# A change to a kernel

A Trainium2 kernel in raw Bass. Each change is traced through the code before it is run; then its result is given, and at the end why.

## The inputs

From the reference program:

~~~python
kernel_name = 'mk_xattn_ffn_d2_seqx_r4_353de1'
~~~

The reference program's inputs, by name, type and shape:

~~~text
x: float32 [8, 256, 512]
ctx_2048: float32 [8, 256, 512]
L0_xattn_theta_w: float32 [128, 256]
L0_xattn_theta_b: float32 [128]
L0_xattn_phi_w: float32 [128, 256]
L0_xattn_phi_b: float32 [128]
L0_xattn_g_w: float32 [128, 256]
L0_xattn_g_b: float32 [128]
L0_xattn_ln_gamma: float32 [128, 512]
L0_xattn_ln_beta: float32 [128, 512]
L0_xattn_out_w: float32 [256, 128]
L0_xattn_out_b: float32 [256]
L0_ffn_w_gating: float32 [2, 512, 2048]
L0_ffn_w_linear: float32 [2048, 512]
L1_xattn_gamma: float32 []
L1_ffn_gate_w: float32 [8, 512]
L1_ffn_gate_b: float32 [8]
L1_ffn_bias: float32 [8]
L1_ffn_w1: float32 [8, 352, 512]
L1_ffn_b1: float32 [8, 352]
L1_ffn_w2: float32 [8, 512, 352]
L1_ffn_b2: float32 [8, 512]
~~~

## The kernel

This version passes the check below. Parts that the changes do not touch are left out, as marked.

~~~python
from contextlib import ExitStack
import concourse.bass as bass
from concourse import mybir
F32 = mybir.dt.float32
BF16 = mybir.dt.bfloat16
F8 = mybir.dt.float8e4
U32 = mybir.dt.uint32
ALU = mybir.AluOpType
ACT = mybir.ActivationFunctionType
AX = mybir.AxisListType
P = 128
EPS = 1e-5
# ... lines 13 to 16 left out
def wait(eng, sem, value):
    if isinstance(value, int) and value <= 0:
        return
    eng.wait_ge(sem, value)
def wait_apart(eng, *counts):
    for sem, value in counts:
        wait(eng, sem, value)
    eng.nop(nofuse=True)
def latent_attention(nc, X, ident_b, ones_f, mean_f, neg_half, x_in, ctx_in, w, load_ffn, fill, B, S, D, L):
# ... lines 26 to 29 left out
    with st:
        def sb(name, shape, dt=F32):
            return st.enter_context(nc.sbuf_tensor("l0_" + name, shape, dt))
        def ps(name, shape, dt=F32):
            return st.enter_context(nc.psum_tensor("l0_" + name, shape, dt))
        def sem(name):
            spent.append(st.enter_context(nc.semaphore("l0_" + name)))
            return spent[-1]
# ... lines 38 to 67 left out
        R = [ps(f"r{k}", [P, 512]) for k in range(2)]
# ... lines 69 to 87 left out
        def steps(eng, step):
            step(0, 0, 0, True, False, False, True)
            step(1, 1, 0, True, True, False, True)
            with eng.Fori(1, B // 2 - 1) as pair:
# ... lines 92 to 254 left out
        def scale_and_shift(eng, i):
            eng.wait_ge(norm_in, 32)
            eng.wait_ge(t1_ok, i - 1)
            eng.tensor_tensor(txb[:, :], txb[:, :], gamma[:, :], ALU.mult).then_inc(gam_ok, 1)
            eng.wait_ge(gam_ok, i - 1)
            eng.tensor_tensor(txb[:, :], txb[:, :], beta[:, :], ALU.add).then_inc(bet_ok, 1)
        @block.vector
        def _(dve):
            dve.memset(ones_b[:, :], 1.0).then_inc(ones_ok, 1)
            def statistics(i):
# ... lines 265 to 273 left out
                dve.tensor_scalar(veps[:, :], mv[:, :, 1], EPS, None, ALU.add).then_inc(veps_ok, 1)
            def normal_rows(i):
# ... lines 276 to 278 left out
                for c in range(DC):
                    dve.tensor_scalar(xln[:, c, :], X[:, bass.ds(i * DC + c, 1), :], mv[:, c, 0:1], rstd[:, c:c + 1],
                                      ALU.subtract, ALU.mult).then_inc(ln_ok, 1)
# ... lines 282 to 293 left out
            def low_part(i, n, high, low):
                dve.wait_ge(high_ok, 2 * i + 1 + n)
                dve.scalar_tensor_tensor(out=low[:, :], in0=R[n][:, :], scalar=bias[:, n:n + 1], in1=high[:, :],
                                         op0=ALU.add, op1=ALU.subtract).then_inc(low_ok, 1)
            def step(i, par, half, now, back, back2, more):
# ... lines 299 to 301 left out
                if back2:
# ... lines 303 to 305 left out
                    dve.tensor_tensor(dev[:, 1:2], dev[:, 0:1], dev[:, 0:1], ALU.mult).then_inc(dev_ok, 1)
                    dve.wait_ge(dev_ok, 3 * i - 4)
                    dve.tensor_tensor(dev[:, 1:2], dev[:, 1:2], tmv[:, 1:2], ALU.add).then_inc(dev_ok, 1)
                if now:
                    low_part(i, 1, phi_h, phi_l)
                if back2:
                    dve.wait_ge(var_ps, i - 1)
                    dve.tensor_scalar(dev[:, 0:1], SM[:, 1:2], EPS, None, ALU.add).then_inc(var_ok, 1)
                if now and more:
                    statistics(i + 1)
                if back2:
                    dve.wait_ge(trs_ok, i - 1)
                    dve.tensor_scalar(txb[:, :], txb[:, :], SM[:, 0:1], trs[:, :], ALU.subtract, ALU.mult).then_inc(t1_ok, 1)
# ... lines 319 to 332 left out
                if back:
                    dve.wait_ge(r0_ok, i)
                    dve.tensor_tensor(sr[:, :], SM[:, :], r0[:, :], ALU.mult).then_inc(sr_ok, 1)
                    dve.wait_ge(sr_ok, i)
                    dve.scalar_tensor_tensor(out=rs[:, :], in0=sr[:, :], scalar=2.0, in1=r0[:, :],
                                             op0=ALU.subtract, op1=ALU.mult).then_inc(recip_ok, 1)
# ... lines 339 to 341 left out
                    dve.scalar_tensor_tensor(out=tx[:, :], in0=PV[:, :], scalar=-1.0, in1=rs[:, :],
                                             op0=ALU.mult, op1=ALU.mult).then_inc(tx_ok, 1)
                if now and more:
                    low_x(i + 1, 1 - par)
                if back2:
                    for o in range(2):
# ... lines 348 to 350 left out
                        dve.scalar_tensor_tensor(out=xo, in0=A[o][:, :], scalar=bias[:, 3 + o:4 + o], in1=xo,
                                                 op0=ALU.add, op1=ALU.add).then_inc(res_ok, 1)
# ... lines 353 to 359 left out
        def _(pool):
# ... lines 361 to 367 left out
            def step(i, par, half, now, back, back2, more):
                if back:
                    pool.wait_ge(exp_ok, TC * i)
                    wait(pool, sum_ps, i - 1)
                    pool.tensor_tensor(psa[:, :], pt[:, 0, :], pt[:, 1, :], ALU.add).then_inc(half_sum, 1)
                    pool.tensor_tensor(psb[:, :], pt[:, 2, :], pt[:, 3, :], ALU.add).then_inc(half_sum, 1)
                    pool.wait_ge(half_sum, 2 * i)
                    pool.tensor_tensor(psa[:, :], psa[:, :], psb[:, :], ALU.add).then_inc(row_sum, 1)
# ... lines 376 to 382 left out
                if now:
# ... lines 384 to 386 left out
                    pool.tensor_tensor(xi, xi, ctxb[par][:, :, :], ALU.add).then_inc(ctx_added, 1)
# ... lines 388 to 398 left out
def gated_ffn(nc, spent, X, ident_b, neg_half, wg8, wl8, w8_ok, fill, fill_spare, F, ctx_in, ident_f, EW, w1, w2, w2b, D, HID, NT):
# ... lines 400 to 402 left out
    NG = NT // G
    TOK = G * P
    st = ExitStack()
    with st:
        def sb(name, shape, dt=F32):
            return st.enter_context(nc.sbuf_tensor("f0_" + name, shape, dt))
        def ps(name, shape, dt=F32):
            return st.enter_context(nc.psum_tensor("f0_" + name, shape, dt))
        def sem(name):
            return st.enter_context(nc.semaphore("f0_" + name))
# ... lines 413 to 456 left out
        def groups(eng, group, first=None):
# ... lines 458 to 548 left out
        def _(dve):
# ... lines 550 to 552 left out
            def aggregate(g):
# ... lines 554 to 557 left out
                dve.tensor_scalar(veps[:, :], mv[:, :, 1], EPS, None, ALU.add).then_inc(veps_ok, 1)
            def normal_rows(g, rows):
                dve.wait_ge(rstd_ok, g + 1)
                wait(dve, xb_ok, g)
                for r in rows:
                    dve.tensor_scalar(x8[:, r, :], X[:, bass.ds(g * G + r, 1), :], mv[:, r, 0:1], rstd[:, r:r + 1],
                                      ALU.subtract, ALU.mult, saturate=False).then_inc(x8_ok, 1)
# ... lines 565 to 585 left out
            def group(g, more):
                wait(dve, y_ps, g * G)
                for m in range(HC):
# ... lines 589 to 592 left out
                    dve.tensor_tensor(prod[m % 2][:, :], gate[m % 2][:, :], up[m % 2][:, :], ALU.mult).then_inc(prod_ok, 1)
# ... lines 594 to 636 left out
        def _(pool):
# ... lines 638 to 641 left out
            def group(g, more):
# ... lines 643 to 652 left out
                for r in range(G):
                    pool.wait_ge(y_ok, g * G + r + 1)
                    xr = X[:, bass.ds(g * G + r, 1), :]
                    pool.tensor_tensor(xr, xr, y[r % 2][:, :], ALU.add).then_inc(res_ok, 1)
            groups(pool, group, power)
class FirstUnit:
    def __init__(self, nc, st, D, DH):
        HU, TC = P // DH, D // P
        def sb(name, shape, dt=F32):
            return st.enter_context(nc.sbuf_tensor("h_" + name, shape, dt))
        def sem(name):
            return st.enter_context(nc.semaphore("h_" + name))
# ... lines 665 to 686 left out
    def statistics(self, dve, X, u):
# ... lines 688 to 692 left out
        dve.tensor_scalar(self.veps[:, :], self.mv[:, 1:2], EPS, None, ALU.add).then_inc(self.veps_ok, 1)
    def queries(self, dve, X, u):
        dve.wait_ge(self.rstd_ok, u + 1)
        wait(dve, self.ql_ok, u)
        dve.tensor_scalar(self.qf[:, :], X[:, u, :], self.mv[:, 0:1], self.rstd[:, :], ALU.subtract, ALU.mult).then_inc(self.qf_ok, 1)
# ... lines 698 to 713 left out
class FirstTiles:
# ... lines 715 to 717 left out
        self.R = R
# ... lines 719 to 726 left out
    def load_tile(self, sp, slots_x, row, i):
        D = self.R.tag_at
        sp.dma_start_transpose(self.xt[i % self.AHEAD], slots_x[bass.ds(row, P), 0:D].bitcast(BF16)).then_inc(self.xt_in[i % self.AHEAD], 16)
    def load_tag(self, sp, slots_x, row, i):
        D = self.R.tag_at
        sp.dma_start(self.tags[i % self.TAGS][:, :], slots_x[bass.ds(row, P), D:D + self.R.tag]).then_inc(self.tag_in[i % self.TAGS], 16)
    def row_of(self, sp, slots_x, i):
        return sp.value_load(self.R.row[0:1, i:i + 1], min_val=0, max_val=slots_x.shape[0] - P)
class Routing:
    def __init__(self, slot, expert, row, ready, capacity, D, E):
        self.slot, self.expert, self.row, self.ready, self.capacity = slot, expert, row, ready, capacity
        self.tag = 1 + E
        self.tag_at = D
        self.width = D + 16
def head_attention(nc, F, T, X, R, ident_f, ones_f, neg_half, ctx_in, ctxt_in, gamma_in, b1, gate_w, gate_b, gate_bias, slots_x, cleared, out_rows, copied, D, DH, E, TILES):
# ... lines 742 to 752 left out
    ROWS_AT = 12
    STACKED = 16 * 3 * HU
    LOGITS, RANKS, COUNTS = P, 160, 192
    BATCHES = [range(0, 4), range(4, 8), range(8, 11), range(11, 14), range(14, 15), range(15, 16)]
    turn = {}
    for u in range(NU):
        for s in range(STEPS):
            if s == ROWS_AT:
                turn["mix", u] = len(turn)
            turn["scores", u, s] = len(turn)
        if u >= 2:
            turn["turned", u - 2] = len(turn)
    turn["mix", NU] = len(turn)
    turn["turned", NU - 2] = len(turn)
    turn["ranks", 3] = len(turn)
    turn["mix", NU + 1] = len(turn)
    turn["turned", NU - 1] = len(turn)
    turn["ranks", 4] = len(turn)
    turn["mix", NU + 2] = len(turn)
    turn["ranks", 5] = len(turn)
    for u in range(1, NU):
        turn["rows", u] = turn["mix", u - 1]
    for j in range(NU):
        turn["logits", j] = turn["mix", j + 3]
    for n in range(3):
        turn["ranks", n] = turn["mix", BATCHES[n][-1] + 4]
    def done(*key):
        return turn[key] + 1
    st = ExitStack()
    with st:
        def sb(name, shape, dt=F32):
            return st.enter_context(nc.sbuf_tensor("l1_" + name, shape, dt))
        def ps(name, shape, dt=F32):
            return st.enter_context(nc.psum_tensor("l1_" + name, shape, dt))
        def sem(name):
            return st.enter_context(nc.semaphore("l1_" + name))
        stack = [F.stack, sb("stack1", [P, 2, HU, D], BF16)]
        VT = [sb(f"vt{k}", [P, TC, P]) for k in range(2)]
        kf, qf = F.kf, F.qf
        parts = [F.parts, sb("parts1", [P, 4, D], BF16)]
        kh, kl, qh, ql = ([p[:, n] for p in parts] for n in range(4))
        negm = [F.negm, sb("negm1", [P, HU, TC])]
        mrow = [F.mrow, sb("mrow1", [HU * TC, P], BF16)]
        PT = [[T.room[:, (HU * r + h) * D:(HU * r + h + 1) * D] for h in range(HU)] for r in range(RING)]
        pvs = [sb(f"pvs{k}", [P, D]) for k in range(2)]
        sums, r0, sr = (sb(n, [P, D]) for n in ("sums", "r0", "sr"))
        gam, neg_gam = sb("gam", [P, 1]), sb("neg_gam", [P, 1])
        gw, gb = sb("gw", [P, FC, E]), sb("gb", [P, 2, E])
        rst6, rmv, rveps, rrstd = sb("rst6", [P, 6]), sb("rmv", [P, 2]), sb("rveps", [P, 1]), sb("rrstd", [P, 1])
        xn, xt = sb("xn", [P, D]), sb("xt", [P, FC, P])
        rows_kept = [sb(f"kept{k}", [P, R.width]) for k in range(KEPT)]
        kept = [r.bitcast(BF16) for r in rows_kept]
        score = sb("score", [P, NU, E])
        top = sb("top", [P, NU, 8])
        which, which_f = sb("which", [P, 4, 8], U32), sb("which_f", [P, NU, 2])
        pick = sb("pick", [P, 4, 2, E])
        both = sb("both", [P, 4, E], BF16)
        ranks, counts = sb("ranks", [P, 4, E]), sb("counts", [P, 4, E])
        place, mine, slot_f = sb("place", [P, 4, E]), sb("mine", [P, 4, 2, E]), sb("slot_f", [P, NU, 2])
        before, ones_b = sb("before", [P, P], BF16), sb("ones_b", [P, P], BF16)
        numbers, tri = sb("numbers", [P, 64]), sb("tri", [P, E, E])
        start, carry = sb("start", [P, E]), sb("carry", [P, E])
        over, tiles, lower = sb("over", [P, E, NU]), sb("tiles", [P, E]), sb("lower", [P, E, E])
# ... lines 816 to 822 stand in the diff
        B = [ps(f"b{k}", [P, D]) for k in range(2)]
        PV, SM = ps("pv", [P, D]), ps("sm", [P, D])
        gam_ok, set_ok, kf_ok = sem("gam"), F.set_ok, F.kf_ok
        stack_ok = [F.stack_ok, sem("stack1")]
        vt_ok = [sem("vt0"), sem("vt1")]
        row_in = [F.row_in, sem("row1")]
        kh_ok, kl_ok, qh_ok, ql_ok, qf_ok = F.kh_ok, F.kl_ok, F.qh_ok, F.ql_ok, F.qf_ok
        a_ps, max_ok = F.a_ps, F.max_ok
        b_ps, b_ok = sem("bps"), sem("bok")
        pv_ps, sum_ps, pv_ok, sums_ok = (sem(n) for n in ("pvps", "sumps", "pv", "sums"))
        ln_ok, r0_ok, sr_ok, vr_ok, ng_ok = (sem(n) for n in ("ln", "r0", "sr", "vr", "ng"))
        tx_ok, res_ok = sem("tx"), sem("res")
        w_in, const_ok, start_ok = sem("w"), sem("const"), sem("start")
        rstat_ok, raggr_ok, rveps_ok, rrstd_ok, xn_ok = (sem(n) for n in ("rstat", "raggr", "rveps", "rrstd", "xn"))
        hi_ok, lo_ok, both_ok, slots_ok, step_ok = (sem(n) for n in ("hi", "lo", "both", "slots", "step"))
        over_ok, weight_ok, tag_ok, gates_ok, table_ok = sem("over"), sem("weight"), sem("tag"), sem("gates"), sem("table")
        sent = [sem(f"sent{k}") for k in range(KEPT)]
        block = st.enter_context(nc.Block())
        def weights_at(u, c, h):
            return PT[(TC * u + c) % RING][h]
        @block.sync
        def _(sp):
            sp.dma_start(gam[:, :], gamma_in.to_broadcast([P, 1])).then_inc(gam_ok, 16)
            def load_stack(u):
                sp.wait_ge(kl_ok, u + 1)
                sp.wait_ge(ql_ok, u + 1)
                if u >= 2:
                    sp.wait_ge(b_ok, done("scores", u - 2, STEPS - 1))
                F.load_stack(sp, u, stack[u % 2], parts[u % 2], stack_ok[u % 2])
            def load_values(u):
                wait(sp, pv_ps, TC * (u - 1))
                sp.dma_start(VT[u % 2][:, :, :], ctxt_in[:, u * TC:u * TC + TC, :]).then_inc(vt_ok[u % 2], 16)
            def place_rows(u):
                sp.wait_ge(b_ok, done("rows", u))
                F.place_rows(sp, stack[u % 2], mrow[u % 2], row_in[u % 2])
            def store_rows(j):
                sp.wait_ge(res_ok, j + 1)
                sp.dma_start(out_rows[:, j, :], X[:, j, :]).then_inc(copied, 16)
            load_values(0)
            F.load_keys(sp, ctx_in, 2)
            load_stack(1)
            load_values(1)
            place_rows(1)
            F.load_keys(sp, ctx_in, 3)
            sp.dma_start(gw[:, :, :], gate_w.rearrange("(c p) e -> p c e", p=P)).then_inc(w_in, 16)
            sp.dma_start(gb[:, 0, :], gate_b.to_broadcast([P, E])).then_inc(w_in, 16)
            sp.dma_start(gb[:, 1, :], gate_bias.to_broadcast([P, E])).then_inc(w_in, 16)
            for u in range(NU):
                if u and u + 1 < NU:
                    load_stack(u + 1)
                    load_values(u + 1)
                    place_rows(u + 1)
                if u + 4 < NU:
                    F.load_keys(sp, ctx_in, u + 4)
                if u >= 3:
                    store_rows(u - 3)
            sp.wait_ge(sum_ps, TC * NU)
            sp.dma_start(T.b1s, b1.to_broadcast([P, E * (b1.shape[1] // E)])).then_inc(T.b1_in, 16)
            for j in range(NU - 3, NU):
                store_rows(j)
            sp.wait_ge(table_ok, 1)
            for j in range(NU - KEPT, NU):
                sp.wait_ge(sent[j % KEPT], 32 * (j // KEPT + 1))
# ... lines 886 to 891 left out
        def _(pe):
# ... lines 893 to 913 left out
            def rank(n, t):
# ... lines 915 to 917 left out
                pe.matmul(B[t % 2][:, RANKS:RANKS + N], before[:, :], chosen, start=True, stop=True)
# ... lines 919 to 1101 left out
        def _(dve):
# ... lines 1103 to 1109 left out
            def normalise(u):
                dve.wait_ge(sr_ok, u + 1)
                dve.wait_ge(vr_ok, u + 1)
                dve.scalar_tensor_tensor(out=pvs[u % 2][:, :], in0=sr[:, :], scalar=2.0, in1=pvs[u % 2][:, :],
                                         op0=ALU.subtract, op1=ALU.mult).then_inc(tx_ok, 1)
            def row_statistics(j):
# ... lines 1116 to 1121 left out
                dve.tensor_scalar(rveps[:, :], rmv[:, 1:2], EPS, None, ALU.add).then_inc(rveps_ok, 1)
            def normal_rows(j):
# ... lines 1124 to 1127 left out
                dve.tensor_scalar(xn[:, :], X[:, j, :], rmv[:, 0:1], rrstd[:, :], ALU.subtract, ALU.mult).then_inc(xn_ok, 1)
            steps = [0]
            def done_step(ins):
                steps[0] += 1
                ins.then_inc(step_ok, 1)
                dve.wait_ge(step_ok, steps[0])
            def across(ap, shape):
                return ap.to_broadcast(shape)
            def choose(n):
                js = BATCHES[n]
                N, lo, hi = len(js), js[0], js[-1] + 1
                dve.wait_ge(b_ok, done("logits", hi - 1))
                for side in range(2):
                    done_step(dve.tensor_tensor(score[:, lo:hi, :], score[:, lo:hi, :], across(gb[:, side:side + 1, :], [P, N, E]), ALU.add))
                for j in js:
                    ins = dve.max(top[:, j, :], score[:, j, :])
                done_step(ins)
                for k, j in enumerate(js):
                    ins = dve.max_index(which[:, k, :], top[:, j, :], score[:, j, :])
                done_step(ins)
                done_step(dve.tensor_copy(which_f[:, lo:hi, :], which[:, 0:N, 0:2]))
                for k in range(2):
                    ins = dve.tensor_tensor(pick[:, 0:N, k, :], across(numbers[:, None, 0:E], [P, N, E]),
                                            across(which_f[:, lo:hi, k:k + 1], [P, N, E]), ALU.is_equal)
                done_step(ins)
                dve.tensor_tensor(both[:, 0:N, :], pick[:, 0:N, 0, :], pick[:, 0:N, 1, :], ALU.add).then_inc(both_ok, 1)
                dve.tensor_tensor(weight[:, 0:N, :], score[:, lo:hi, :], across(top[:, lo:hi, 0:1], [P, N, E]), ALU.subtract).then_inc(over_ok, 1)
            def gates(n):
                js = BATCHES[n]
                N = len(js)
                dve.wait_ge(weight_ok, n + 1)
                dve.wait_ge(both_ok, n + 1)
                done_step(dve.tensor_tensor(weight[:, 0:N, :], weight[:, 0:N, :], both[:, 0:N, :], ALU.mult))
                done_step(dve.tensor_reduce(den[:, 0:N], weight[:, 0:N, :], AX.X, ALU.add))
                done_step(dve.reciprocal(den[:, 0:N], den[:, 0:N]))
                for k, j in enumerate(js):
                    if j >= KEPT:
                        dve.wait_ge(sent[j % KEPT], 32 * (j // KEPT))
                    ins = dve.tensor_scalar(rows_kept[j % KEPT][:, R.tag_at + 1:R.tag_at + R.tag], weight[:, k, :], den[:, k:k + 1], None, ALU.mult)
                ins.then_inc(gates_ok, 1)
            def place_batch(n):
                js = BATCHES[n]
                N, lo, hi = len(js), js[0], js[-1] + 1
                dve.wait_ge(b_ok, done("ranks", n))
                for k in range(N):
                    dve.tensor_tensor(place[:, k, :], ranks[:, k, :], carry[:, :], ALU.add)
                    done_step(dve.tensor_tensor(carry[:, :], carry[:, :], counts[:, k, :], ALU.add))
                for k in range(2):
                    ins = dve.tensor_tensor(mine[:, 0:N, k, :], pick[:, 0:N, k, :], place[:, 0:N, :], ALU.mult)
                done_step(ins)
                done_step(dve.tensor_reduce(slot_f[:, lo:hi, :], mine[:, 0:N, :, :], AX.X, ALU.add))
                dve.tensor_copy(R.slot[:, lo:hi, :], slot_f[:, lo:hi, :]).then_inc(slots_ok, 1)
            def tile_table():
                done_step(dve.tensor_tensor(base[:, :], carry[:, :], start[:, :], ALU.subtract))
                done_step(dve.scalar_tensor_tensor(out=over[:, :, :], in0=across(numbers[:, None, 0:NU], [P, E, NU]), scalar=float(P),
                                                   in1=across(base[:, :, None], [P, E, NU]), op0=ALU.mult, op1=ALU.is_lt))
                done_step(dve.tensor_reduce(tiles[:, :], over[:, :, :], AX.X, ALU.add))
                done_step(dve.tensor_tensor(lower[:, :, :], tri[:, :, :], across(tiles[:, None, :], [P, E, E]), ALU.mult))
                done_step(dve.tensor_reduce(base[:, :], lower[:, :, :], AX.X, ALU.add))
                done_step(dve.tensor_tensor(end[:, :], base[:, :], tiles[:, :], ALU.add))
                done_step(dve.tensor_tensor(passed, across(numbers[:, 0:TILES, None], [P, TILES, E]),
                                            across(end[:, None, :], [P, TILES, E]), ALU.is_ge))
                done_step(dve.tensor_tensor(skipped, passed, across(tiles[:, None, :], [P, TILES, E]), ALU.mult))
                dve.tensor_reduce(expert_f[:, :], passed, AX.X, ALU.add)
                done_step(dve.tensor_reduce(skip_f[:, :], skipped, AX.X, ALU.add))
                dve.tensor_scalar(R.expert[:, :], expert_f[:, :], float(E - 1), None, ALU.min)
                done_step(dve.scalar_tensor_tensor(out=row_f[:, :], in0=expert_f[:, :], scalar=float(R.capacity // P), in1=numbers[:, 0:TILES],
                                                   op0=ALU.mult, op1=ALU.add))
# ... lines 1196 to 1202 stand in the diff
                maxima(1, j)
            dve.wait_ge(gam_ok, 16)
            dve.tensor_scalar(neg_gam[:, :], gam[:, :], -1.0, None, ALU.mult).then_inc(ng_ok, 1)
            F.queries(dve, X, 2)
            for u in range(NU):
                if u + 1 < NU:
                    maxima(u + 1, 2)
                if u == 3:
                    dve.wait_ge(const_ok, 6 + KEPT)
                    dve.wait_ge(w_in, 48)
                    dve.tensor_scalar(start[:, :], numbers[:, 0:E], float(R.capacity), None, ALU.mult).then_inc(start_ok, 1)
                    dve.wait_ge(start_ok, 1)
                    done_step(dve.tensor_copy(carry[:, :], start[:, :]))
                if u >= 2:
                    row_statistics(u - 2)
                if u + 1 < NU:
                    maxima(u + 1, 3)
                if u >= 2:
                    normal_rows(u - 2)
                if u + 3 < NU:
                    F.statistics(dve, X, u + 3)
                if u + 2 < NU:
                    maxima(u + 2, 0)
                if u:
                    normalise(u - 1)
                if u + 2 < NU:
                    maxima(u + 2, 1)
                if u + 3 < NU:
                    F.queries(dve, X, u + 3)
                for n in range(3):
                    if u == BATCHES[n][-1] + 3:
                        choose(n)
                    if u == BATCHES[n][-1] + 4:
                        gates(n)
                        place_batch(n)
            row_statistics(NU - 2)
            normal_rows(NU - 2)
            choose(3)
            normalise(NU - 1)
            gates(3)
            place_batch(3)
            row_statistics(NU - 1)
            normal_rows(NU - 1)
            choose(4)
            gates(4)
            place_batch(4)
            choose(5)
            gates(5)
            place_batch(5)
            tile_table()
        @block.gpsimd
        def _(pool):
            def keys(u):
                if u >= 2:
                    pool.wait_ge(kf_ok, 16 * u + 16)
                    pool.wait_ge(a_ps, 2 * TC * (u - 1))
                    pool.wait_ge(stack_ok[u % 2], STACKED * (u // 2))
                    pool.tensor_copy(kh[u % 2][:, :], kf[:, :]).then_inc(kh_ok, 1)
                F.low_keys(pool, parts[u % 2], u)
            def queries(u):
                if u >= 2:
                    pool.wait_ge(qf_ok, u + 1)
                    pool.tensor_copy(qh[u % 2][:, :], qf[:, :]).then_inc(qh_ok, 1)
                F.low_queries(pool, parts[u % 2], u)
            def with_reciprocals(u):
                pool.wait_ge(sums_ok, u + 1)
                pool.wait_ge(r0_ok, u + 1)
                wait(pool, tx_ok, u)
                pool.tensor_tensor(sr[:, :], sums[:, :], r0[:, :], ALU.mult).then_inc(sr_ok, 1)
                pool.wait_ge(pv_ok, u + 1)
                pool.tensor_tensor(pvs[u % 2][:, :], pvs[u % 2][:, :], r0[:, :], ALU.mult).then_inc(vr_ok, 1)
            def add(u):
                pool.wait_ge(tx_ok, u + 1)
                pool.tensor_tensor(X[:, u, :], X[:, u, :], pvs[u % 2][:, :], ALU.add).then_inc(res_ok, 1)
            def row_power(j):
                pool.wait_ge(rveps_ok, j + 1)
                wait(pool, xn_ok, j)
                pool.tensor_tensor(rrstd[:, :], rveps[:, :], neg_half[:, 0:1], ALU.pow).then_inc(rrstd_ok, 1)
            def low_rows(j):
                pool.wait_ge(hi_ok, j + 1)
                pool.tensor_tensor(kept[j % KEPT][:, D:2 * D], xn[:, :], kept[j % KEPT][:, 0:D], ALU.subtract).then_inc(lo_ok, 1)
                pool.iota(rows_kept[j % KEPT][:, R.tag_at:R.tag_at + 1].bitcast(U32), pattern=[[0, 1]], base=j * P, channel_multiplier=1).then_inc(tag_ok, 1)
            def send(n, js):
                pool.wait_ge(slots_ok, n + 1)
                pool.wait_ge(gates_ok, n + 1)
                for j in js:
                    pool.wait_ge(lo_ok, j + 1)
                    pool.wait_ge(tag_ok, j + 1)
                    for k in range(2):
                        pool.indirect_dma_start(out=slots_x, out_offset=bass.IndirectOffsetOnAxis(ap=R.slot[:, j, k:k + 1], axis=0),
                                                in_=rows_kept[j % KEPT][:, :], in_offset=None).then_inc(sent[j % KEPT], 16)
            keys(1)
            queries(1)
            F.power(pool, neg_half, 2)
            pool.wait_ge(F.rstd_ok, 3)
            pool.memset(stack[1][M0:M0 + 1, 0, :, :], 1.0).then_inc(set_ok, 1)
            pool.wait_ge(set_ok, 2)
            keys(2)
            pool.memset(ones_b[:, :], 1.0).then_inc(const_ok, 1)
            pool.memset(tri[:, :, :], 1.0).then_inc(const_ok, 1)
            pool.iota(numbers[:, :], pattern=[[1, 64]], base=0, channel_multiplier=0,
# ... lines 1304 to 1310 stand in the diff
                               pattern=[[1, P]], channel_multiplier=-1).then_inc(const_ok, 1)
            pool.affine_select(out=tri[:, :, :], in_=tri[:, :, :], compare_op=ALU.is_gt, fill=0.0, base=0,
                               pattern=[[1, E], [-1, E]], channel_multiplier=0).then_inc(const_ok, 1)
            for u in range(NU):
                if u >= 2:
                    add(u - 2)
                if u + 2 < NU:
                    queries(u + 2)
                if u == 8:
                    pool.wait_ge(cleared, CLEARS)
                for n in range(3):
                    first = BATCHES[n][-1] + 5
                    if n < 2 and first <= u < first + 2:
                        send(n, BATCHES[n][2 * (u - first):2 * (u - first) + 2])
                    if n == 2 and u == first:
                        send(n, BATCHES[n])
                if u >= 2:
                    row_power(u - 2)
                if u + 3 < NU:
                    keys(u + 3)
                if u:
                    with_reciprocals(u - 1)
                if u + 3 < NU:
                    F.power(pool, neg_half, u + 3)
                if u >= 2:
                    low_rows(u - 2)
            add(NU - 2)
            row_power(NU - 2)
            with_reciprocals(NU - 1)
            low_rows(NU - 2)
            add(NU - 1)
            row_power(NU - 1)
            send(3, BATCHES[3])
            low_rows(NU - 1)
            send(4, BATCHES[4])
            send(5, BATCHES[5])
            for j in range(NU - KEPT, NU):
                pool.wait_ge(sent[j % KEPT], 32 * (j // KEPT + 1))
def experts(nc, R, T, EW, ident_b, slots_x, out, copied, NT, TILES):
    D, E, H, FC, HC = EW.D, EW.E, EW.H, EW.FC, EW.HC
    HL = H - (HC - 1) * P
# ... lines 1352 to 1357 stand in the diff
            return st.enter_context(nc.sbuf_tensor("ex_" + name, shape, dt))
        def ps(name, shape, dt=F32):
            return st.enter_context(nc.psum_tensor("ex_" + name, shape, dt))
        def sem(name):
            return st.enter_context(nc.semaphore("ex_" + name))
        w1p, w2p = EW.w1, EW.w2
        b1s, xt, tags = T.b1s, T.xt, T.tags
        pre = [sb(f"pre{k}", [P, H]) for k in range(2)]
        hf = [sb(f"hf{k}", [P, H]) for k in range(2)]
        hh = [sb(f"hh{k}", [P, HW], BF16) for k in range(2)]
        hl = [sb(f"hl{k}", [P, HW], BF16) for k in range(2)]
        ht = [sb(f"ht{k}", [P, 2, HC, P], BF16) for k in range(2)]
        y = [sb(f"y{k}", [P, D]) for k in range(YS)]
        HP = [ps(f"hp{k}", [P, 512]) for k in range(2)]
# ... lines 1372 to 1383 stand in the diff
                row = T.row_of(sp, slots_x, i)
                wait(sp, h_ps, i - AHEAD + 1)
                T.load_tile(sp, slots_x, row, i)
                if i >= TAGS:
                    landed(sp, i - TAGS)
                T.load_tag(sp, slots_x, row, i)
        @block.tensor
        def _(pe):
            def expert(i):
                return pe.value_load(R.expert[0:1, i:i + 1], min_val=0, max_val=E - 1)
            def hidden(i, e):
                pe.wait_ge(xt_in[i % AHEAD], 16 * (i // AHEAD + 1))
                wait(pe, pre_ok, i - 1)
                k = 0
                for f in range(FC):
                    for wp, xp in ((0, 0), (1, 0), (0, 1)):
                        mm = pe.matmul(HP[i % 2][:, 0:H], xt[i % AHEAD][:, xp * FC + f, :], w1p[wp][:, bass.ds(e, 1), f * H:(f + 1) * H],
                                       start=k == 0, stop=k == 3 * FC - 1)
                        k += 1
                mm.then_inc(h_ps, 1)
            def turn_hidden(i):
                wait(pe, ht_ok, i - 1)
                for n, (part, made) in enumerate(((hh, hh_ok), (hl, hl_ok))):
                    pe.wait_ge(made, i + 1)
                    for m in range(HC):
                        mm = pe.transpose(HT[i % 2][:, n, m, :], part[i % 2][:, m * P:(m + 1) * P], ident_b[:, :])
                mm.then_inc(ht_ps, 1)
            def outputs(i, e):
                pe.wait_ge(ht_ok, i + 1)
                wait(pe, y_ok, i - 1)
                k = 0
                for m in range(HC):
                    K = P if m < HC - 1 else HL + 1
                    for n, wp in ((0, 0), (0, 1), (1, 0)):
                        mm = pe.matmul(YP[i % 2][:, :], ht[i % 2][0:K, n, m, :], w2p[wp][0:K, bass.ds(e, 1), m * D:(m + 1) * D],
                                       start=k == 0, stop=k == 3 * HC - 1)
                        k += 1
                mm.then_inc(y_ps, 1)
            pe.wait_ge(edge_ok, 8)
            for i in range(-1, TILES + 1):
                if i + 1 < TILES:
                    hidden(i + 1, expert(i + 1))
                if i >= 1:
                    outputs(i - 1, expert(i - 1))
                if 0 <= i < TILES:
                    turn_hidden(i)
        @block.scalar
        def _(act):
            def silu(i):
                act.wait_ge(pre_ok, i + 1)
                wait(act, hl_ok, i - 1)
                act.activation(hf[i % 2][:, :], pre[i % 2][:, :], ACT.Silu).then_inc(hf_ok, 1)
                act.wait_ge(hf_ok, i + 1)
                wait(act, ht_ps, i - 1)
                act.activation(hh[i % 2][:, 0:H], hf[i % 2][:, :], ACT.Copy).then_inc(hh_ok, 1)
            act.wait_ge(edge_ok, 8)
            for i in range(TILES):
                silu(i)
        @block.vector
        def _(dve):
            for b in (*hh, *hl):
                dve.memset(b[:, H:H + 1], 1.0 if b in hh else 0.0).then_inc(edge_ok, 1)
                dve.memset(b[:, H + 1:HW], 0.0).then_inc(edge_ok, 1)
            def bias(i):
                e = dve.value_load(R.expert[0:1, i:i + 1], min_val=0, max_val=E - 1)
                dve.wait_ge(h_ps, i + 1)
                wait(dve, hf_ok, i - 1)
                dve.tensor_tensor(pre[i % 2][:, None, :], HP[i % 2][:, None, 0:H], b1s[:, bass.ds(e, 1), :], ALU.add).then_inc(pre_ok, 1)
            def hidden_turned(i):
                dve.wait_ge(ht_ps, i + 1)
                wait(dve, y_ps, i - 1)
                dve.tensor_copy(ht[i % 2][:, :, :, :], HT[i % 2][:, :, :, :]).then_inc(ht_ok, 1)
            def low_parts(i):
                dve.wait_ge(hh_ok, i + 1)
                wait(dve, ht_ps, i - 1)
                dve.tensor_tensor(hl[i % 2][:, 0:H], hf[i % 2][:, :], hh[i % 2][:, 0:H], ALU.subtract).then_inc(hl_ok, 1)
            def outputs(i):
                e = dve.value_load(R.expert[0:1, i:i + 1], min_val=0, max_val=E - 1)
                dve.wait_ge(y_ps, i + 1)
                dve.wait_ge(tag_in[i % TAGS], 16 * (i // TAGS + 1))
                if i >= YS:
                    landed(dve, i - YS)
                dve.tensor_scalar(y[i % YS][:, :], YP[i % 2][:, :], tags[i % TAGS][:, bass.ds(e + 1, 1)], None, ALU.mult)\
                    .then_inc(y_ok, 1)
            dve.wait_ge(b1_in, 16)
            for i in range(-1, TILES + 1):
                if i + 1 < TILES:
                    bias(i + 1)
                    low_parts(i + 1)
                if i >= 1:
                    outputs(i - 1)
                if 0 <= i < TILES:
                    hidden_turned(i)
        @block.gpsimd
        def _(pool):
# ... lines 1479 to 1499 stand in the diff
    NT = B * S // P
    with ExitStack() as st:
        def sb(name, shape, dt=F32):
            return st.enter_context(nc.sbuf_tensor(name, shape, dt))
        X = sb("X", [P, NT, D])
        ident_b = sb("ident_b", [P, P], BF16)
        ident_f = sb("ident_f", [P, P])
        ones_f = sb("ones_f", [P, P])
        mean_f = sb("mean_f", [P, P])
        neg_half = sb("neg_half", [P, 16])
        HID = t["w_linear"].shape[0]
        E = t["w1"].shape[0]
# ... lines 1512 to 1518 stand in the diff
        assert E == NB and (FILL * (NB - 1) + REST * NB) * P == E * CAP
        slots_x = nc.dram_tensor("slots_x", [SLOTS, R.width], F32).ap()
        cleared = st.enter_context(nc.semaphore("cleared"))
        copied = st.enter_context(nc.semaphore("copied"))
        f8 = ExitStack()
        wg8 = f8.enter_context(nc.sbuf_tensor("wg8", [P, D // P, 2 * HID], F8, side="right"))
        empty = f8.enter_context(nc.sbuf_tensor("empty", [P, 2, R.width], F32, side="right"))
        wl8 = f8.enter_context(nc.sbuf_tensor("wl8", [P, HID // P, D], F8, side="right"))
        w8_ok = st.enter_context(nc.semaphore("w8_ok"))
        ctxt_rows = t["ctx_t"].rearrange("u (c p) r -> p (u c) r", p=P)
        x_rows = t["x"].rearrange("b (c p) d -> p (b c) d", p=P)
        ctx_rows = t["ctx"].rearrange("b (c p) d -> p (b c) d", p=P)
        zeroed = st.enter_context(nc.semaphore("zeroed"))
        const_ok = st.enter_context(nc.semaphore("const_ok"))
        with nc.Block() as block:
            @block.gpsimd
            def _(pool):
                pool.memset(ident_b[:, :], 0.0).then_inc(zeroed, 1)
                pool.memset(ident_f[:, :], 0.0).then_inc(zeroed, 1)
                pool.memset(ones_f[:, :], 1.0).then_inc(const_ok, 1)
                pool.memset(mean_f[:, :], 1.0 / P).then_inc(const_ok, 1)
                pool.memset(neg_half[:, :], -0.5).then_inc(const_ok, 1)
                pool.wait_ge(zeroed, 2)
                for m in (ident_b, ident_f):
                    pool.affine_select(out=m[:, :], in_=m[:, :], compare_op=ALU.not_equal, fill=1.0, base=0,
                                       pattern=[[-1, P]], channel_multiplier=1).then_inc(const_ok, 1)
                pool.memset(empty[:, :, :], 0.0).then_inc(zeroed, 1)
                pool.wait_ge(zeroed, 3)
                for k in range(2):
                    pool.iota(empty[:, k, R.tag_at:R.tag_at + 1].bitcast(U32), pattern=[[0, 1]], base=(NT + k) * P, channel_multiplier=1)\
                        .then_inc(const_ok, 1)
                pool.wait_ge(const_ok, 7)
        def fill(sp, first, tiles):
            part = slots_x[bass.ds(first * P, tiles * P), :].rearrange("(i p) d -> p i d", p=P)
            sp.dma_start(part, empty[:, 0:1, :].to_broadcast(part.shape)).then_inc(cleared, 16)
        def fill_spare(sp):
            part = slots_x[E * CAP:SLOTS, :].rearrange("(i p) d -> p i d", p=P)
            for k in range(2):
                of_kind = part[:, k:SPARE:2, :]
                sp.dma_start(of_kind, empty[:, k:k + 1, :].to_broadcast(of_kind.shape)).then_inc(cleared, 16)
        def load_ffn(pool):
            pool.dma_start(wg8[:, :, :], t["w_gating"]).then_inc(w8_ok, 16)
            pool.dma_start(wl8[:, :, :], t["w_linear"].rearrange("(m p) d -> p m d", p=P)).then_inc(w8_ok, 16)
        spent = latent_attention(nc, X, ident_b, ones_f, mean_f, neg_half, x_rows, ctx_rows, t, load_ffn, fill, B, S, D, L)
        EW = ExpertWeights(sb, D, H, E)
        first = ExitStack()
        F = FirstUnit(nc, first, D, 32)
        gated_ffn(nc, spent, X, ident_b, neg_half, wg8, wl8, w8_ok, fill, fill_spare, F, ctx_rows, ident_f, EW, t["w1"], t["w2"], t["w2b"], D, HID, NT)
        f8.close()
        T = FirstTiles(nc, first, F, R, D, H, E)
        head_attention(nc, F, T, X, R, ident_f, ones_f, neg_half, ctx_rows, ctxt_rows, t["attn_gamma"], t["b1"], t["gate_w"], t["gate_b"], t["gate_bias"],
                       slots_x, cleared, out[0:NT * P, :].rearrange("(j p) d -> p j d", p=P), copied, D, 32, E, TILES)
        experts(nc, R, T, EW, ident_b, slots_x, out, copied, NT, TILES)
        first.close()
def lay_out(inputs):
    import numpy as np
    a = {k: np.asarray(v) for k, v in inputs.items()}
    L0, F0, L1 = "L0_xattn_", "L0_ffn_", "L1_ffn_"
    E, H, D = a[L1 + "w1"].shape
    full = (H - 1) // 128 * 128
    w1, w2 = (a[L1 + n].transpose(0, 2, 1) for n in ("w1", "w2"))
    laid = {
        "x": a["x"], "ctx": a["ctx_2048"], "ctx_t": a["ctx_2048"].reshape(-1, 128, a["x"].shape[2]).transpose(0, 2, 1),
# ... lines 1582 to 1607 left out
~~~

## The check

Each version is built for the chip and then run in the instruction-level simulator with its race detector on. The run must end, and the outputs must be finite and agree with the reference within bounds. A version can fail by a data race, a semaphore race, a deadlock, NaN or inf, wrong values, a read of memory that it has not written, or a refusal by the build. The simulator fills memory that was never written with NaN and refuses most reads of bytes that still belong to an earlier tile.

## Change 1, to the kernel above

~~~diff
--- before.py
+++ after.py
@@ -816,7 +816,7 @@
         base, end = sb("base", [P, E]), sb("end", [P, E])
         passed, skipped = (PT[1][2 + k][:, 0:TILES * E].rearrange("p (t e) -> p t e", e=E) for k in range(2))
         expert_f, skip_f, row_f = sb("expert_f", [P, TILES]), sb("skip_f", [P, TILES]), sb("row_f", [P, TILES])
-        parity = sb("parity", [P, TILES + 1])
+        parity = sb("parity", [P, TILES // 3 * 3 + 3])
         turn_at = sb("turn_at", [P, TILES])
         weight, den = sb("weight", [P, 4, E]), sb("den", [P, 4])
         A = [ps(f"a{k}", [P, 2, D]) for k in range(2)]
@@ -1196,7 +1196,9 @@
                 done_step(dve.tensor_tensor(row_f[:, :], row_f[:, :], skip_f[:, :], ALU.subtract))
                 dve.tensor_scalar(R.row[:, :], row_f[:, :], float(P), None, ALU.mult).then_inc(table_ok, 1)
                 done_step(dve.tensor_tensor(turn_at[:, 1:TILES], expert_f[:, 1:TILES], expert_f[:, 0:TILES - 1], ALU.not_equal))
-                done_step(dve.scalar_tensor_tensor(out=R.ready[:, 1:TILES], in0=turn_at[:, 1:TILES], scalar=16.0, in1=parity[:, 0:TILES - 1],
+                dve.scalar_tensor_tensor(out=R.ready[:, 0, 2:TILES], in0=turn_at[:, 2:TILES], scalar=16.0, in1=parity[:, 0:TILES - 2],
+                                         op0=ALU.mult, op1=ALU.add)
+                done_step(dve.scalar_tensor_tensor(out=R.ready[:, 1, 2:TILES], in0=turn_at[:, 2:TILES], scalar=16.0, in1=parity[:, 1:TILES - 1],
                                                    op0=ALU.mult, op1=ALU.add))
             F.statistics(dve, X, 2)
             for j in range(EARLY):
@@ -1304,7 +1306,7 @@
                       allow_small_or_imprecise_dtypes=True).then_inc(const_ok, 1)
             for b in rows_kept:
                 pool.memset(b[:, R.tag_at:R.width], 0.0).then_inc(const_ok, 1)
-            pool.iota(parity[:, :], pattern=[[16, (TILES + 1) // 2], [0, 2]], base=0, channel_multiplier=0,
+            pool.iota(parity[:, :], pattern=[[16, TILES // 3 + 1], [0, 3]], base=0, channel_multiplier=0,
                       allow_small_or_imprecise_dtypes=True).then_inc(const_ok, 1)
             pool.wait_ge(const_ok, 4 + KEPT)
             pool.affine_select(out=before[:, :], in_=ones_b[:, :], compare_op=ALU.is_gt, fill=0.0, base=0,
@@ -1352,6 +1354,7 @@
     HW = HC * P
     AHEAD, TAGS = T.AHEAD, T.TAGS
     YS = 4
+    UNDER_WAY = 3
     st = ExitStack()
     with st:
         def sb(name, shape, dt=F32):
@@ -1372,12 +1375,12 @@
         HT = [ps(f"htp{k}", [P, 2, HC, P], BF16) for k in range(2)]
         YP = [ps(f"yp{k}", [P, D]) for k in range(2)]
         b1_in, edge_ok, xt_in, tag_in = T.b1_in, sem("edge"), T.xt_in, T.tag_in
-        added = [sem("added0"), sem("added1")]
+        added = [sem(f"added{k}") for k in range(UNDER_WAY)]
         h_ps, pre_ok, hf_ok, hh_ok, hl_ok, ht_ps, ht_ok, y_ps, y_ok = (
             sem(n) for n in ("hps", "pre", "hf", "hh", "hl", "htps", "ht", "yps", "y"))
         block = st.enter_context(nc.Block())
         def landed(eng, i):
-            eng.wait_ge(added[i % 2], 16 * (i // 2 + 1))
+            eng.wait_ge(added[i % UNDER_WAY], 16 * (i // UNDER_WAY + 1))
         @block.sync
         def _(sp):
             for i in range(2, TILES):
@@ -1479,21 +1482,22 @@
             def add(i):
                 pool.wait_ge(y_ok, i + 1)
                 pool.wait_ge(tag_in[i % TAGS], 16 * (i // TAGS + 1))
-                if i >= 2:
-                    landed(pool, i - 2)
-                if 1 <= i < 3:
+                if i >= UNDER_WAY:
+                    landed(pool, i - UNDER_WAY)
+                if 1 <= i < 5:
                     landed(pool, i - 1)
-                if i >= 3:
-                    before = pool.value_load(R.ready[0:1, i:i + 1], min_val=16, max_val=16 * TILES)
-                    pool.wait_ge(added[(i - 1) % 2], before)
-                    pool.nop(nofuse=True)
+                if i >= 5:
+                    for n in (2, 1):
+                        before = pool.value_load(R.ready[0:1, 2 - n, i:i + 1], min_val=16, max_val=16 * TILES)
+                        pool.wait_ge(added[(i - n) % UNDER_WAY], before)
+                        pool.nop(nofuse=True)
                 pool.indirect_dma_start(out=out, out_offset=bass.IndirectOffsetOnAxis(ap=tags[i % TAGS][:, 0:1].bitcast(U32), axis=0),
                                         in_=y[i % YS][:, :], in_offset=None, compute_op=ALU.add).then_inc(added[i % 2], 16)
             pool.wait_ge(copied, 16 * NT)
             for i in range(TILES):
                 add(i)
-            landed(pool, TILES - 2)
-            landed(pool, TILES - 1)
+            for i in range(TILES - UNDER_WAY, TILES):
+                landed(pool, i)
 def program(nc, t, out):
     B, S, D = t["x"].shape
     L = t["out_w"].shape[0]
@@ -1512,7 +1516,7 @@
         H = t["b1"].shape[1] // E
         TILES = 2 * NT + E - 1
         CAP = NT * P
-        R = Routing(sb("slot", [P, NT, 2], U32), sb("expert", [P, TILES], U32), sb("row", [P, TILES], U32), sb("ready", [P, TILES], U32),
+        R = Routing(sb("slot", [P, NT, 2], U32), sb("expert", [P, TILES], U32), sb("row", [P, TILES], U32), sb("ready", [P, 2, TILES], U32),
                     CAP, D, E)
         SLOTS = E * CAP + E * P - P
         SPARE = E - 1
~~~

### Trace

1. The hunks in order:
   - `parity` becomes `[P, TILES // 3 * 3 + 3]`.
   - `tile_table` writes two rows of `R.ready`, columns 2 to TILES-1, the first without `done_step`.
   - The `iota` on `parity` uses pattern `[[16, TILES // 3 + 1], [0, 3]]`.
   - `UNDER_WAY = 3` is added in `experts`.
   - `added` grows from two semaphores to three, and `landed` uses modulus and divisor `UNDER_WAY`.
   - `add(i)` changes its waits: `landed(i - 3)`, `landed(i - 1)` for 1 <= i < 5, then two loaded thresholds from i = 5.
   - The tail waits for the last three tiles.
   - `R.ready` becomes `[P, 2, TILES]` U32.

2. `parity` size against the iota: the pattern emits (TILES // 3 + 1) * 3 elements per partition and the tile has TILES // 3 * 3 + 3, the same number. Element j is 16 * (j // 3): 0, 0, 0, 16, 16, 16, 32. The reads `parity[:, 0:TILES - 2]` and `parity[:, 1:TILES - 1]` stay inside, and the pool's `iota` writes all of it under that name and increments `const_ok`. DVE's printed `wait_ge(const_ok, 6 + KEPT)` at u == 3 precedes `tile_table`. The increment count on `const_ok` is unchanged, since the iota is only re-patterned. Closed.

3. Does `turn_at` cover the columns read? It is written for 1:TILES with a `done_step` after it, and read for 2:TILES. Input and output widths agree: TILES - 2 on all operands. The output `R.ready[:, 0, 2:TILES]` is a plain SBUF slice of a U32 tile, legal for VectorE.

   Is the first write, without a semaphore, a hazard to its neighbour? The second `scalar_tensor_tensor` writes row 1 and reads only `turn_at` and `parity`, so the two touch no common written bytes. Row 0's reader is the pool in `experts`, in a later `nc.Block()`. The end of the Block that stands between them is builder behaviour outside the printed code. No conflict shows in the printed lines.

4. Are the thresholds meaningful? Suppose increments for tile t go to semaphore t % 3. Tile t is then landed at 16 * (t // 3 + 1).
   - Row 0 at i holds 16 * turn + 16 * ((i - 2) // 3), so a turn demands tile i - 2 landed. No turn demands only the earlier tile i - 5.
   - Row 1 does the same for i - 1.
   - At i = 5, the minimum is parity[3] = 16 in row 0 and parity[4] = 16 in row 1, which meets `min_val=16`.
   - Columns 0 and 1 are unwritten, but only i >= 5 is loaded.
   - If the turn lies between i - 2 and i - 1, tile i - 1 already waited for i - 2 before it was issued, so tile i needs no wait of its own.

   The scheme is consistent under that assumption about the increments.

5. Is the assumption true? The line that increments, which the diff shows as context and leaves unaltered, is `.then_inc(added[i % 2], 16)`. The waits use `added[i % UNDER_WAY]`, with three semaphores. By that line only `added[0]` and `added[1]` are ever raised. In the printed code of `experts` no other line increments any of `added`; SP, DVE and pool only wait through `landed`.

6. `add` by hand on the pool:
   - i = 0: waits `y_ok >= 1` and `tag_in[0] >= 16`; no `landed`. The DMA will raise `added[0]` to 16.
   - i = 1: `landed(pool, 0)` waits `added[0] >= 16`, met by DMA 0. The DMA raises `added[1]` to 16.
   - i = 2: `landed(pool, 1)` waits `added[1] >= 16`, met. The DMA raises `added[0]`, since 2 % 2 = 0, to 32.
   - i = 3: `landed(pool, 0)` waits `added[0] >= 16`, already true. Then, since 1 <= 3 < 5, `landed(pool, 2)` waits `added[2] >= 16 * (2 // 3 + 1)` = 16. `added[2]` is 0, and DMA 2 went to `added[0]`.

   Could a later DMA raise `added[2]`? All later ones come from this same pool program after the wait, and i % 2 never gives 2. The wait is unsatisfiable. TILES = 2 * NT + E - 1 is above 3, as NT has row counts like 16 in `BATCHES`, so i = 3 is always reached.

7. Can a semaphore race be met before that? DMA 2 shares `added[0]` with DMA 0. The pool issued it after seeing 16 from DMA 0, so the value 16 is reached by DMA 0 alone and the two are not in flight together. The Trainium skill's DMA page warns that two DMAs in flight on one semaphore can let a wait pass early; here only one is in flight per semaphore up to i = 3. DVE's `landed(dve, 0)` in `outputs(4)` waits `added[0] >= 16`, which DMA 0 alone meets. `landed(dve, 1)` waits `added[1] >= 16`, met by DMA 1 only. No ambiguous meeting occurs before the stall.

8. Can a data race come first? DMA 1 is issued after DMA 0 landed and DMA 2 after DMA 1, so the accumulating writes to `out` are serial. `y[i % YS]` with YS = 4 is rewritten at `outputs(4)` only after `landed(dve, 0)`, and at `outputs(5)` after `landed(dve, 1)`. `outputs(6)` waits `added[2]` and stalls as well. The value of TAGS is in a left-out line; SP's tag reload waits through the same `landed`, so a reuse of tile 2's tag slot stalls too.

9. Space and build: the growth is one row of TILES words, at most two `parity` words and one semaphore, all small. The new 3-D slice in `value_load`, `R.ready[0:1, 2 - n, i:i + 1]`, picks one element. Nothing printed makes the build refuse.

10. Weighing: the tables and thresholds hold together, but the increment still goes round two semaphores while every wait goes round three. At i = 3 the pool waits for a count on `added[2]` that nothing produces. This is certain on every schedule and nothing found comes before it. The forecast is a hang in the experts block.

Verdict before the run: it deadlocks (chance of passing: 2 in 100).

### Result

The version deadlocked.

~~~text
DeadlockException: Deadlock detected!
simulate(): machine quiescent with 5 timeline(s) still parked — deadlock:
  The program has branches, so an instruction said to be still to come may never run.
  Core 0: DVE is stuck at I-17386 (FusedRegOps, just before kernel.py:1469): ex_added2 (Sem158) is 0 and must be >= 16. Nothing found on this core adds to it under that name.
  Core 0: PL is stuck at I-15876 (RegisterMove, just before kernel.py:1494): ex_added2 (Sem158) is 0 and must be >= 16. Nothing found on this core adds to it under that name.
  Core 0: SP is stuck at I-16919 (FusedRegOps, just before kernel.py:732): ex_added2 (Sem158) is 0 and must be >= 16. Nothing found on this core adds to it under that name.
  Core 0: PE is stuck at I-10668 (EventSemaphore, just before kernel.py:1421): ex_ht (Sem151) is 7 and must be >= 8. DVE I-14519 (TensorCopy, kernel.py:1458) would add 1, but comes 3 instructions after I-17386, where DVE is stuck; 31 more instructions would add to it.
  Core 0: ACT is stuck at I-13994 (EventSemaphore, just before kernel.py:1438): ex_pre (Sem156) is 9 and must be >= 10. DVE I-14531 (TensorTensor, kernel.py:1454) would add 1, but comes 9 instructions after I-17386, where DVE is stuck; 29 more instructions would add to it.
~~~

## Why change 1 failed

Another version passed the same check. Against the failing version:

~~~diff
--- before.py
+++ after.py
@@ -1374,8 +1374,8 @@
         HP = [ps(f"hp{k}", [P, 512]) for k in range(2)]
         HT = [ps(f"htp{k}", [P, 2, HC, P], BF16) for k in range(2)]
         YP = [ps(f"yp{k}", [P, D]) for k in range(2)]
+        added = [sem(f"added{k}") for k in range(UNDER_WAY)]
         b1_in, edge_ok, xt_in, tag_in = T.b1_in, sem("edge"), T.xt_in, T.tag_in
-        added = [sem(f"added{k}") for k in range(UNDER_WAY)]
         h_ps, pre_ok, hf_ok, hh_ok, hl_ok, ht_ps, ht_ok, y_ps, y_ok = (
             sem(n) for n in ("hps", "pre", "hf", "hh", "hl", "htps", "ht", "yps", "y"))
         block = st.enter_context(nc.Block())
@@ -1492,7 +1492,7 @@
                         pool.wait_ge(added[(i - n) % UNDER_WAY], before)
                         pool.nop(nofuse=True)
                 pool.indirect_dma_start(out=out, out_offset=bass.IndirectOffsetOnAxis(ap=tags[i % TAGS][:, 0:1].bitcast(U32), axis=0),
-                                        in_=y[i % YS][:, :], in_offset=None, compute_op=ALU.add).then_inc(added[i % 2], 16)
+                                        in_=y[i % YS][:, :], in_offset=None, compute_op=ALU.add).then_inc(added[i % UNDER_WAY], 16)
             pool.wait_ge(copied, 16 * NT)
             for i in range(TILES):
                 add(i)
~~~

The waits were moved to three semaphores while the increment stayed on two. `landed` and the pool's threshold waits index `added[i % UNDER_WAY]`, with `UNDER_WAY = 3`, but the accumulating DMA still ends in `.then_inc(added[i % 2], 16)`. So tile 0 raises `added[0]`, tile 1 `added[1]`, tile 2 `added[0]` again, and `added[2]` is never raised by any printed line.

At i = 3 the pool runs `landed(pool, i - 1)`, that is `added[2] >= 16 * (2 // 3 + 1)` = 16, and parks. The message agrees: `ex_added2 (Sem158) is 0 and must be >= 16`, with "Nothing found on this core adds to it under that name". DVE and SP park on the same semaphore. Both reach it through `landed`; DVE's is likely `landed(dve, 2)` in `outputs(6)`. PE and ACT are stuck behind DVE: their missing increments to `ex_ht` and `ex_pre` come 3 and 9 instructions after DVE's stuck one.

The repair's line `.then_inc(added[i % UNDER_WAY], 16)` puts each increment where its wait looks, and cures the fault. Moving the `added` line above `b1_in` alters only creation order.

A chip would hang too: the skill page on hangs names an unsatisfiable semaphore wait as a usual cause. Not run on a chip.

The trace in hindsight. The forecast was right. Step 5 decided it, by reading the unaltered `.then_inc(added[i % 2], 16)` against three-way waits; step 6 reached the pool's stall at i = 3 on `added[2]`, 0 against 16, as the message prints.

Step 8 is right that `outputs(6)` stalls as well: with YS = 4 it waits for tile 2. PE's `ex_ht` of 7 and ACT's `ex_pre` of 9 place DVE after `hidden_turned(6)` and the ninth `bias`, with `hidden_turned(7)` and the tenth `bias` still due, which fits a stop inside `outputs(6)`.

One clause of step 5 is inexact: the pool waits on `added` not only through `landed` but also directly, by `pool.wait_ge(added[(i - n) % UNDER_WAY], before)`; that is a wait too, so the step's conclusion stands. Step 8 leaned on the left-out value of TAGS, and step 3 on the Block's end. The result settles the stall; the passing version, which keeps the new tables, supports steps 2 to 4.

To carry over. When a change alters how many semaphores a stream rotates over, check that the increment's index uses the same modulus as every wait, including an increment that the diff shows only as context.
